# A change to a kernel

A Trainium2 kernel in Tile for eight cores. Each change is traced through the code before it is run; then its result is given, and at the end why.

## The inputs

From the reference program:

~~~python
kernel_name = 'mk_cond_resid_d2_seqx_r2_6e4bb0'
_drawn_inputs = setup_float32
def setup_float32(seed: int=0):
    np.random.seed(seed)
    _w = jnp.asarray
    def _rec_inputs():
        import jax
        import jax.numpy as jnp
        _rk = jax.random.key(0)
        x = -1.528e-05 + 0.9999 * jax.random.normal(jax.random.fold_in(_rk, 1), (128, 128, 512), jnp.float32)
        _lenS = 128 - jax.random.randint(jax.random.fold_in(_rk, 7), (128,), 0, max(1, 128 // 4) + 1, jnp.int32)
        _lenS2 = 128 - jax.random.randint(jax.random.fold_in(_rk, 8), (128,), 0, max(1, 128 // 4) + 1, jnp.int32)
        cond_1024 = -0.00608245 + 1.00131 * jax.random.normal(jax.random.fold_in(_rk, 11), (128, 512), jnp.float32)
        return (x, cond_1024)
    x, cond_1024 = _rec_inputs()
    def _L0_cond_setup():
        import jax, jax.numpy as jnp
        import numpy as np
        LATENT = 512
        key = jax.random.key(0)
        k1, k2, k3, k4 = jax.random.split(key, 4)
        B, T, D = (64, 256, LATENT)
        h_t = jax.random.normal(k1, (B, D), dtype=jnp.float32)
        z = jax.random.normal(k2, (B, T, D), dtype=jnp.float32)
        bound = 1.0 / np.sqrt(2 * D)
        W = jax.random.uniform(k3, (D, 2 * D), minval=-bound, maxval=bound, dtype=jnp.float32)
        b = jax.random.uniform(k4, (D,), minval=-bound, maxval=bound, dtype=jnp.float32)
        alpha = jnp.full((D,), 0.1, dtype=jnp.float32)
        return {'h_t': h_t, 'z': z, 'W': W, 'b': b, 'alpha': alpha}
    _L0_cond_all = _L0_cond_setup()
    _L0_cond_in = {k: v for k, v in _L0_cond_all.items() if k in ('W', 'b', 'alpha')}
    del _L0_cond_all
    def _L1_cond_setup():
        import jax, jax.numpy as jnp
        import numpy as np
        N, T, D, H = (64, 256, 512, 512)
        key = jax.random.key(0)
        k1, k2, k3, k4 = jax.random.split(key, 4)
        x = jax.random.normal(k1, (N, T, D), dtype=jnp.float32)
        h0 = jax.random.normal(k2, (N, H), dtype=jnp.float32)
        Wx = jax.random.normal(k3, (D, H), dtype=jnp.float32) / jnp.sqrt(jnp.float32(D))
        Wh = jax.random.normal(k4, (H, H), dtype=jnp.float32) / jnp.sqrt(jnp.float32(H))
        b = jnp.zeros((H,), dtype=jnp.float32)
        return {'x': x, 'h0': h0, 'Wx': Wx, 'Wh': Wh, 'b': b}
    _L1_cond_all = _L1_cond_setup()
    _L1_cond_in = {k: v for k, v in _L1_cond_all.items() if k in ('Wx', 'Wh', 'b')}
    del _L1_cond_all
    return {'x': x, 'cond_1024': cond_1024, 'L0_cond_W': _L0_cond_in['W'], 'L0_cond_b': _L0_cond_in['b'], 'L0_cond_alpha': _L0_cond_in['alpha'], 'L1_cond_Wx': _L1_cond_in['Wx'], 'L1_cond_Wh': _L1_cond_in['Wh'], 'L1_cond_b': _L1_cond_in['b']}
def setup_float32(seed=0):
    import zlib
    import numpy as np
    out = dict(_drawn_inputs(seed))
    spreads = {'L0_cond_alpha': (0.10000000149011612, 0.6), 'L1_cond_b': (0.0, 0.1)}
    factors = {'L0_cond_b': 26.719}
    for name, (base, spread) in spreads.items():
        noise = np.random.default_rng([zlib.crc32(name.encode()), seed]).standard_normal(out[name].shape)
        drawn = base * np.exp(spread * noise) if base else spread * noise
        out[name] = jnp.asarray(drawn.astype(out[name].dtype))
    for name, factor in factors.items():
        out[name] = (out[name] * factor).astype(out[name].dtype)
    return out
def setup_inputs():
    return {k: jnp.asarray(v).astype(jnp.bfloat16) for k, v in setup_float32(0).items()}
~~~

## The kernel

This version passes the check below.

~~~python
from concourse import bass, mybir
F32 = mybir.dt.float32
BF = mybir.dt.bfloat16
ACTF = mybir.ActivationFunctionType
ALU = mybir.AluOpType
ENG = mybir.EngineType
T = 128
NB = 16
D = 512
B = 16
def input_shard_spec():
    return {
        "x": (("core_a", "core_b", "hbm"), None, None),
        "cond_1024": (("core_a", "core_b", "hbm"), None),
    }
def kernel(tc, ins, outs):
    nc = tc.nc
    out = outs[0]
    x = ins["x"]
    pe, act, dve, pool, sp = nc.tensor, nc.scalar, nc.vector, nc.gpsimd, nc.sync
    pid = nc.sync.partition_id()
    is0 = pid == 0
    from contextlib import ExitStack
    es = ExitStack()
    with es:
        cst = es.enter_context(tc.tile_pool(name="cst", bufs=1))
        recvp = es.enter_context(tc.tile_pool(name="recvp", bufs=1))
        ring = es.enter_context(tc.tile_pool(name="ring", bufs=1))
        ident = cst.tile([128, 128], BF, name="ident")
        wT = [cst.tile([128, 8, 512], BF, name="wT0")][0]
        wx = cst.tile([128, 4, 512], BF, name="wx")
        wh = cst.tile([128, 4, 512], BF, name="wh")
        wnat = cst.tile([128, 4, 1024], BF, name="wnat")
        b0 = cst.tile([128, 512], BF, name="b0")
        b1 = cst.tile([128, 512], BF, name="b1")
        ones = cst.tile([128, 128], BF, name="ones")
        condn = cst.tile([16, 512], BF, name="condn")
        aln = cst.tile([4, 128], BF, name="aln")
        leak4 = cst.tile([128, 4], F32, name="leak4")
        leak = cst.tile([128, 4, 16], F32, name="leak")
        hinit = cst.tile([128, 4, 16], BF, name="hinit")
        sg = [cst.tile([128, 32, 2], F32, name=f"sg{i}") for i in range(2)]
        v = [cst.tile([128, 32, 2], F32, name=f"v{i}") for i in range(2)]
        recv = [recvp.tile([128, 8, 512], BF, name=f"recv{j}") for j in range(NB)]
        def rtile(shape, dt, tag, bufs):
            return ring.tile(shape, dt, name=tag, tag=tag, bufs=bufs)
        xs_t = {}
        def load_x(j):
            t = rtile([128, 512], BF, "xs", 4)
            sp.dma_start(out=t[:], in_=x[:, 8 * j:8 * j + 8, :].rearrange("b t d -> t b d"))
            xs_t[j] = t
        W = ins["L0_cond_W"]
        load_x(0)
        sp.dma_start(out=condn[:], in_=ins["cond_1024"][:, :])
        act.dma_start(out=wnat[:, 0:2, :], in_=W[0:256, :].rearrange("(o p) k -> p o k", p=128))
        sp.dma_start(out=wnat[:, 2:4, :], in_=W[256:512, :].rearrange("(o p) k -> p o k", p=128))
        act.dma_start(out=aln[:], in_=ins["L0_cond_alpha"][:].rearrange("(c p) -> c p", c=4))
        pool.memset(b0[:], 0.0)
        pool.memset(b1[:], 0.0)
        pool.memset(ones[:], 1.0)
        dve.memset(sg[0][:], 0.0)
        dve.memset(sg[1][:], 0.0)
        dve.memset(ident[:], 1.0)
        pool.affine_select(out=ident[:], in_=ident[:], pattern=[[-1, 128]], compare_op=ALU.is_equal,
                           fill=0.0, base=0, channel_multiplier=1)
        sp.dma_start(out=b0[0:1, :], in_=ins["L0_cond_b"][:].rearrange("(o d) -> o d", o=1))
        load_x(1)
        act.dma_start(out=wx[:], in_=ins["L1_cond_Wx"][:, :].rearrange("(k p) o -> p k o", p=128))
        act.dma_start(out=wh[:], in_=ins["L1_cond_Wh"][:, :].rearrange("(k p) o -> p k o", p=128))
        sp.dma_start(out=b1[0:1, :], in_=ins["L1_cond_b"][:].rearrange("(o d) -> o d", o=1))
        load_x(2)
        with tc.tile_pool(name="pro", bufs=4, space=bass.MemoryType.PSUM) as pro:
            pc = pro.tile([128, 4, 16], BF, name="pc", bufs=1)
            for c in range(4):
                pe.transpose(pc[:, c, :], condn[:, 128 * c:128 * c + 128], ident[:16, :16])
            dve.tensor_copy(hinit[:], pc[:])
            pa = pro.tile([128, 4], BF, name="pa", bufs=1)
            pe.transpose(pa[:], aln[:], ident[:4, :4])
            dve.tensor_scalar(leak4[:], pa[:], -1.0, 1.0, ALU.mult, ALU.add)
            for c in range(4):
                dve.tensor_copy(leak[:, c, :], leak4[:, c:c + 1].to_broadcast([128, 16]))
            for kc in (4, 5, 6, 7, 0, 1, 2, 3):
                pt = pro.tile([128, 512], BF, name="pt")
                for o in range(4):
                    pe.transpose(pt[:, 128 * o:128 * o + 128], wnat[:, o, 128 * kc:128 * kc + 128], ident[:])
                (dve.tensor_copy if kc % 2 else act.copy)(wT[:, kc, :], pt[:])
        psum = es.enter_context(tc.tile_pool(name="psum", bufs=1, space=bass.MemoryType.PSUM))
        def ptile(shape, dt, tag, bufs):
            return psum.tile(shape, dt, name=tag, tag=tag, bufs=bufs)
        u_t, w_t, xT_t, ZL_t, H0_t, X1_t, H1_t, tin_t, tout_t, Y_t = ({} for _ in range(10))
        def in_transpose(j, c):
            if c == 0:
                tin_t[j] = ptile([128, 4, 128], BF, "tin", 1)
                xT_t[j] = rtile([128, 4, 8, 16], BF, "xT", 4)
            pe.transpose(tin_t[j][:, c, :], xs_t[j][:, 128 * c:128 * c + 128], ident[:])
        def in_evac(j):
            dve.tensor_copy(xT_t[j][:].rearrange("p c t b -> p c (t b)"), tin_t[j][:])
        def zfill(j):
            ZL_t[j] = rtile([128, 8, 4, 16, 2], F32, "ZL", 3)
            for c in range(4):
                pool.tensor_copy(ZL_t[j][:, :, c, :, 0], xT_t[j][:, c, :, :])
        def proj0(j, i):
            m, r = divmod(i, 5)
            if i == 0:
                u_t[j] = [ptile([128, 8, 2, 16], F32, "uA", 2), ptile([128, 8, 2, 16], F32, "uB", 2)]
            dst = u_t[j][m // 2][:, :, m % 2, :]
            st = (m % 2 == 0 and r == 0)
            if r == 0:
                pe.matmul(dst, b0[:, 128 * m:128 * m + 128], ones[:], start=st, stop=False, skip_group_check=True)
            else:
                k = r - 1
                pe.matmul(dst, wT[:, 4 + k, 128 * m:128 * m + 128], xT_t[j][:, k].rearrange("p t b -> p (t b)"),
                          start=False, stop=False, skip_group_check=True)
        def proj1(q, i):
            j, h = divmod(q, 2)
            m, r = divmod(i, 5)
            if i == 0:
                w_t[q] = ptile([128, 4, 4, 16], F32, "w", 2)
            dst = w_t[q][:, :, m, :]
            st = (i == 0)
            if r == 0:
                pe.matmul(dst, b1[:, 128 * m:128 * m + 128], ones[:, 0:64], start=st, stop=False, skip_group_check=True)
            else:
                k = r - 1
                pe.matmul(dst, wx[:, k, 128 * m:128 * m + 128],
                          X1_t[j][:, k, 4 * h:4 * h + 4, :].rearrange("p t b -> p (t b)"),
                          start=False, stop=False, skip_group_check=True)
        def h0_prev(t, k):
            if t == 0:
                return hinit[:, k, :]
            j, i = divmod(t - 1, 8)
            return H0_t[j][:, k, i, :]
        def h1_prev(t, k):
            if t == 0:
                return hinit[:, k, :]
            j, i = divmod(t - 1, 8)
            return H1_t[j][:, k, i, :]
        def hl(t, half):
            j, i = divmod(t, 8)
            src = hinit[:, 2 * half:2 * half + 2, :] if t == 0 else \
                H0_t[(t - 1) // 8][:, 2 * half:2 * half + 2, (t - 1) % 8, :]
            dve.tensor_tensor(ZL_t[j][:, i, 2 * half:2 * half + 2, :, 1], src, leak[:, 2 * half:2 * half + 2, :], ALU.mult)
        def l0_pe(t):
            j, i = divmod(t, 8)
            for kk in (0, 1):
                for mm in (0, 1):
                    for m in (2 * mm, 2 * mm + 1):
                        for k in (2 * kk, 2 * kk + 1):
                            pe.matmul(u_t[j][mm][:, i, m % 2, :], wT[:, k, 128 * m:128 * m + 128], h0_prev(t, k),
                                      start=False, stop=(k == 3), skip_group_check=True)
        def l0_elem(t):
            j, i = divmod(t, 8)
            if i == 0:
                H0_t[j] = rtile([128, 4, 8, 16], BF, "H0", 3)
            for a in (0, 1):
                act.activation(sg[a][:, :, 1], u_t[j][a][:, i, :, :].rearrange("p c b -> p (c b)"), ACTF.Sigmoid)
                dve.tensor_tensor_scan(v[a][:].rearrange("p n w -> p (n w)"),
                                       sg[a][:].rearrange("p n w -> p (n w)"),
                                       ZL_t[j][:, i, 2 * a:2 * a + 2].rearrange("p c b w -> p (c b w)"),
                                       0.0, ALU.mult, ALU.add)
            for a in (0, 1):
                act.activation(H0_t[j][:, 2 * a:2 * a + 2, i, :], v[a][:, :, 1].rearrange("p (c b) -> p c b", c=2), ACTF.Tanh)
                if t + 1 < T:
                    hl(t + 1, a)
        def x1add(q):
            j, h = divmod(q, 2)
            if h == 0:
                X1_t[j] = rtile([128, 4, 8, 16], BF, "X1", 4)
            s = slice(4 * h, 4 * h + 4)
            pool.tensor_tensor(X1_t[j][:, :, s, :], xT_t[j][:, :, s, :], H0_t[j][:, :, s, :], ALU.add)
        def l1_pe(t):
            q, i = divmod(t, 4)
            for m in range(4):
                for k in range(4):
                    pe.matmul(w_t[q][:, i, m, :], wh[:, k, 128 * m:128 * m + 128], h1_prev(t, k),
                              start=False, stop=(k == 3), skip_group_check=True)
        def l1_act(t):
            q, i = divmod(t, 4)
            j, i8 = divmod(t, 8)
            if i8 == 0:
                H1_t[j] = rtile([128, 4, 8, 16], BF, "H1", 3)
            act.activation(H1_t[j][:, :, i8, :], w_t[q][:, i, :, :], ACTF.Tanh)
        def out_pe(j, c):
            if c == 0:
                tout_t[j] = ptile([128, 512], F32, "tout", 1)
                Y_t[j] = rtile([128, 512], BF, "Y", 3)
            d = tout_t[j][:, 128 * c:128 * c + 128]
            pe.matmul(d, X1_t[j][:, c].rearrange("p t b -> p (t b)"), ident[:], start=(c == 0), stop=False, skip_group_check=True)
            pe.matmul(d, H1_t[j][:, c].rearrange("p t b -> p (t b)"), ident[:], start=False, stop=True, skip_group_check=True)
        def out_evac(j, c):
            s = slice(128 * c, 128 * c + 128)
            dve.tensor_copy(Y_t[j][:, s], tout_t[j][:, s])
        cc = es.enter_context(tc.collective(replica_groups=[list(range(8))], shared_outs=[r[:] for r in recv], sems=NB))
        def send(j):
            inc = cc.remote_dma_broadcast_einops(recv[j][:], Y_t[j][:], remote_sem=cc.sems[j], repeat="R p f -> S p R f")
            cc.wait_inc(cc.sems[j], inc, acquire=[recv[j][:]])
        def store(j):
            for r in range(8):
                sp.dma_start(out=out[16 * r:16 * r + 16, 8 * j:8 * j + 8, :].rearrange("b t d -> t b d"),
                             in_=recv[j][:, r, :], cond=is0)
        with tc.manual_schedule(engines={ENG.PE, ENG.Activation, ENG.DVE, ENG.Pool}):
            for j in (0, 1):
                for c in range(4):
                    in_transpose(j, c)
                in_evac(j)
                zfill(j)
                if j == 0:
                    for i in range(20):
                        proj0(0, i)
            hl(0, 0)
            hl(0, 1)
            LAG = 9
            for t in range(T + 24):
                j, i = divmod(t, 8)
                if i == 0 and j + 3 < NB:
                    load_x(j + 3)
                if t < T:
                    l0_pe(t)
                    l0_elem(t)
                s = t - LAG
                if 0 <= s < T:
                    l1_pe(s)
                    l1_act(s)
                q, qi = divmod(t - 5, 4)
                if 0 <= q < T // 4:
                    for n in range(5 * qi, 5 * qi + 5):
                        proj1(q, n)
                if j + 1 < NB:
                    for n in range((20 * i) // 8, (20 * (i + 1)) // 8):
                        proj0(j + 1, n)
                if j + 2 < NB and i < 4:
                    in_transpose(j + 2, i)
                    if i == 3:
                        in_evac(j + 2)
                        zfill(j + 2)
                if t < T and t % 4 == 3:
                    x1add(t // 4)
                jo, io = divmod(t - LAG - 8, 8)
                if 0 <= jo < NB:
                    if io < 4:
                        out_pe(jo, io)
                        out_evac(jo, io)
                    if io == 4:
                        send(jo)
                        store(jo)
~~~

## The check

Each version is built for the chip and then run in the instruction-level simulator with its race detector on. The run must end, and the outputs must be finite and agree with the reference within bounds. A version can fail by a data race, a semaphore race, a deadlock, NaN or inf, wrong values, a read of memory that it has not written, or a refusal by the build. The simulator fills memory that was never written with NaN and refuses most reads of bytes that still belong to an earlier tile. Tile gives a tile its slot at its first write; tiles of one tag take their slots in the order in which the code first writes them, while other ready work may be reordered; a deadlock over slots is found when the kernel is built. The race detector takes semaphore waits and drains, with what follows from them, as order. Queue order serves between TensorE's matmuls and transposes, except in the row-tile case below; on another engine it does not order a compute instruction's write after an earlier compute instruction's read, whatever the distance. It also counts as data races, when nothing orders them, two engines on one PSUM bank and 32-partition quadrant, reads included; two matmuls from different row tiles of one tiling mode into one bank and quadrant; and two Pool instructions in which different Q7 cores both read or both write the same 16 partitions, the cores being counted from each operand's start partition. A wait on an engine's compute instruction covers its earlier compute instructions. Most reads of SBUF or PSUM bytes last written under another tensor's name are refused, padding included.

## Change 1, to the kernel above

~~~diff
--- before.py
+++ after.py
@@ -8,6 +8,7 @@
 NB = 16
 D = 512
 B = 16
+LAG = 5
 def input_shard_spec():
     return {
         "x": (("core_a", "core_b", "hbm"), None, None),
@@ -26,105 +27,67 @@
         cst = es.enter_context(tc.tile_pool(name="cst", bufs=1))
         recvp = es.enter_context(tc.tile_pool(name="recvp", bufs=1))
         ring = es.enter_context(tc.tile_pool(name="ring", bufs=1))
+        psum = es.enter_context(tc.tile_pool(name="psum", bufs=1, space=bass.MemoryType.PSUM))
         ident = cst.tile([128, 128], BF, name="ident")
-        wT = [cst.tile([128, 8, 512], BF, name="wT0")][0]
+        wT = cst.tile([128, 8, 512], BF, name="wT")
         wx = cst.tile([128, 4, 512], BF, name="wx")
         wh = cst.tile([128, 4, 512], BF, name="wh")
-        wnat = cst.tile([128, 4, 1024], BF, name="wnat")
-        b0 = cst.tile([128, 512], BF, name="b0")
-        b1 = cst.tile([128, 512], BF, name="b1")
-        ones = cst.tile([128, 128], BF, name="ones")
+        wnat = [cst.tile([128, 1024], BF, name=f"wnat{o}") for o in range(4)]
+        zeros = cst.tile([128, 512], BF, name="zeros")
         condn = cst.tile([16, 512], BF, name="condn")
-        aln = cst.tile([4, 128], BF, name="aln")
-        leak4 = cst.tile([128, 4], F32, name="leak4")
+        small = cst.tile([12, 128], BF, name="small")
+        cols = cst.tile([128, 12], F32, name="cols")
         leak = cst.tile([128, 4, 16], F32, name="leak")
+        b1rep = cst.tile([128, 4, 16], F32, name="b1rep")
         hinit = cst.tile([128, 4, 16], BF, name="hinit")
-        sg = [cst.tile([128, 32, 2], F32, name=f"sg{i}") for i in range(2)]
-        v = [cst.tile([128, 32, 2], F32, name=f"v{i}") for i in range(2)]
+        GRP = ((0, 1), (1, 3), (3, 4))
+        sg = [cst.tile([128, 16 * (b - a), 2], F32, name=f"sg{a}") for a, b in GRP]
         recv = [recvp.tile([128, 8, 512], BF, name=f"recv{j}") for j in range(NB)]
+        def ptile(shape, dt, tag, bufs=1):
+            return psum.tile(shape, dt, name=tag, tag=tag, bufs=bufs)
         def rtile(shape, dt, tag, bufs):
             return ring.tile(shape, dt, name=tag, tag=tag, bufs=bufs)
+        u1 = ptile([128, 4, 8, 1, 16], F32, "u1")
+        u2 = ptile([128, 2, 8, 2, 16], F32, "u2")
+        u3 = ptile([128, 4, 8, 1, 16], F32, "u3")
+        def u_blk(g, j):
+            return (u1, u2, u3)[g][:, j % (4, 2, 4)[g]]
+        def u_m(m, j):
+            g, mm = ((0, 0), (1, 0), (1, 1), (2, 0))[m]
+            return u_blk(g, j)[:, :, mm, :]
         xs_t = {}
-        def load_x(j):
+        def load_x(j, eng=None):
             t = rtile([128, 512], BF, "xs", 4)
-            sp.dma_start(out=t[:], in_=x[:, 8 * j:8 * j + 8, :].rearrange("b t d -> t b d"))
+            (eng or sp).dma_start(out=t[:], in_=x[:, 8 * j:8 * j + 8, :].rearrange("b t d -> t b d"))
             xs_t[j] = t
-        W = ins["L0_cond_W"]
-        load_x(0)
-        sp.dma_start(out=condn[:], in_=ins["cond_1024"][:, :])
-        act.dma_start(out=wnat[:, 0:2, :], in_=W[0:256, :].rearrange("(o p) k -> p o k", p=128))
-        sp.dma_start(out=wnat[:, 2:4, :], in_=W[256:512, :].rearrange("(o p) k -> p o k", p=128))
-        act.dma_start(out=aln[:], in_=ins["L0_cond_alpha"][:].rearrange("(c p) -> c p", c=4))
-        pool.memset(b0[:], 0.0)
-        pool.memset(b1[:], 0.0)
-        pool.memset(ones[:], 1.0)
-        dve.memset(sg[0][:], 0.0)
-        dve.memset(sg[1][:], 0.0)
-        dve.memset(ident[:], 1.0)
-        pool.affine_select(out=ident[:], in_=ident[:], pattern=[[-1, 128]], compare_op=ALU.is_equal,
-                           fill=0.0, base=0, channel_multiplier=1)
-        sp.dma_start(out=b0[0:1, :], in_=ins["L0_cond_b"][:].rearrange("(o d) -> o d", o=1))
-        load_x(1)
-        act.dma_start(out=wx[:], in_=ins["L1_cond_Wx"][:, :].rearrange("(k p) o -> p k o", p=128))
-        act.dma_start(out=wh[:], in_=ins["L1_cond_Wh"][:, :].rearrange("(k p) o -> p k o", p=128))
-        sp.dma_start(out=b1[0:1, :], in_=ins["L1_cond_b"][:].rearrange("(o d) -> o d", o=1))
-        load_x(2)
-        with tc.tile_pool(name="pro", bufs=4, space=bass.MemoryType.PSUM) as pro:
-            pc = pro.tile([128, 4, 16], BF, name="pc", bufs=1)
-            for c in range(4):
-                pe.transpose(pc[:, c, :], condn[:, 128 * c:128 * c + 128], ident[:16, :16])
-            dve.tensor_copy(hinit[:], pc[:])
-            pa = pro.tile([128, 4], BF, name="pa", bufs=1)
-            pe.transpose(pa[:], aln[:], ident[:4, :4])
-            dve.tensor_scalar(leak4[:], pa[:], -1.0, 1.0, ALU.mult, ALU.add)
-            for c in range(4):
-                dve.tensor_copy(leak[:, c, :], leak4[:, c:c + 1].to_broadcast([128, 16]))
-            for kc in (4, 5, 6, 7, 0, 1, 2, 3):
-                pt = pro.tile([128, 512], BF, name="pt")
-                for o in range(4):
-                    pe.transpose(pt[:, 128 * o:128 * o + 128], wnat[:, o, 128 * kc:128 * kc + 128], ident[:])
-                (dve.tensor_copy if kc % 2 else act.copy)(wT[:, kc, :], pt[:])
-        psum = es.enter_context(tc.tile_pool(name="psum", bufs=1, space=bass.MemoryType.PSUM))
-        def ptile(shape, dt, tag, bufs):
-            return psum.tile(shape, dt, name=tag, tag=tag, bufs=bufs)
-        u_t, w_t, xT_t, ZL_t, H0_t, X1_t, H1_t, tin_t, tout_t, Y_t = ({} for _ in range(10))
+        w_t, xT_t, ZL_t, H0_t, X1_t, H1_t, YT_t, tin_t, tout_t, Y_t = ({} for _ in range(10))
         def in_transpose(j, c):
             if c == 0:
-                tin_t[j] = ptile([128, 4, 128], BF, "tin", 1)
+                tin_t[j] = ptile([128, 4, 128], BF, "tin")
                 xT_t[j] = rtile([128, 4, 8, 16], BF, "xT", 4)
             pe.transpose(tin_t[j][:, c, :], xs_t[j][:, 128 * c:128 * c + 128], ident[:])
-        def in_evac(j):
-            dve.tensor_copy(xT_t[j][:].rearrange("p c t b -> p c (t b)"), tin_t[j][:])
-        def zfill(j):
-            ZL_t[j] = rtile([128, 8, 4, 16, 2], F32, "ZL", 3)
-            for c in range(4):
-                pool.tensor_copy(ZL_t[j][:, :, c, :, 0], xT_t[j][:, c, :, :])
-        def proj0(j, i):
-            m, r = divmod(i, 5)
-            if i == 0:
-                u_t[j] = [ptile([128, 8, 2, 16], F32, "uA", 2), ptile([128, 8, 2, 16], F32, "uB", 2)]
-            dst = u_t[j][m // 2][:, :, m % 2, :]
-            st = (m % 2 == 0 and r == 0)
-            if r == 0:
-                pe.matmul(dst, b0[:, 128 * m:128 * m + 128], ones[:], start=st, stop=False, skip_group_check=True)
-            else:
-                k = r - 1
-                pe.matmul(dst, wT[:, 4 + k, 128 * m:128 * m + 128], xT_t[j][:, k].rearrange("p t b -> p (t b)"),
-                          start=False, stop=False, skip_group_check=True)
-        def proj1(q, i):
+        def in_evac(j, c, n=1):
+            dve.tensor_copy(xT_t[j][:, c:c + n].rearrange("p c t b -> p c (t b)"), tin_t[j][:, c:c + n, :])
+        def zfill(j, c):
+            if c == 0:
+                ZL_t[j] = rtile([128, 8, 4, 16, 2], F32, "ZL", 3)
+            pool.tensor_copy(ZL_t[j][:, :, c, :, 0], xT_t[j][:, c, :, :])
+        def ubias(j, m):
+            act.activation(u_m(m, j), zeros[:, 0:128].rearrange("p (t b) -> p t b", t=8), ACTF.Identity,
+                           bias=cols[:, 4 + m:5 + m])
+        def proj0(j, m, k):
+            pe.matmul(u_m(m, j), wT[:, 4 + k, 128 * m:128 * m + 128], xT_t[j][:, k],
+                      start=False, stop=False, skip_group_check=True)
+        def wbias(q, h):
+            if h == 0 and q not in w_t:
+                w_t[q] = ptile([128, 4, 4, 16], F32, "w", 2)
+            s = slice(2 * h, 2 * h + 2)
+            dve.tensor_copy(w_t[q][:, s], b1rep[:].unsqueeze(1).to_broadcast([128, 2, 4, 16]))
+        def proj1(q, m, k):
             j, h = divmod(q, 2)
-            m, r = divmod(i, 5)
-            if i == 0:
-                w_t[q] = ptile([128, 4, 4, 16], F32, "w", 2)
-            dst = w_t[q][:, :, m, :]
-            st = (i == 0)
-            if r == 0:
-                pe.matmul(dst, b1[:, 128 * m:128 * m + 128], ones[:, 0:64], start=st, stop=False, skip_group_check=True)
-            else:
-                k = r - 1
-                pe.matmul(dst, wx[:, k, 128 * m:128 * m + 128],
-                          X1_t[j][:, k, 4 * h:4 * h + 4, :].rearrange("p t b -> p (t b)"),
-                          start=False, stop=False, skip_group_check=True)
+            pe.matmul(w_t[q][:, :, m, :], wx[:, k, 128 * m:128 * m + 128],
+                      X1_t[j][:, k, 4 * h:4 * h + 4, :],
+                      start=False, stop=False, skip_group_check=True)
         def h0_prev(t, k):
             if t == 0:
                 return hinit[:, k, :]
@@ -135,61 +98,86 @@
                 return hinit[:, k, :]
             j, i = divmod(t - 1, 8)
             return H1_t[j][:, k, i, :]
-        def hl(t, half):
-            j, i = divmod(t, 8)
-            src = hinit[:, 2 * half:2 * half + 2, :] if t == 0 else \
-                H0_t[(t - 1) // 8][:, 2 * half:2 * half + 2, (t - 1) % 8, :]
-            dve.tensor_tensor(ZL_t[j][:, i, 2 * half:2 * half + 2, :, 1], src, leak[:, 2 * half:2 * half + 2, :], ALU.mult)
-        def l0_pe(t):
-            j, i = divmod(t, 8)
-            for kk in (0, 1):
-                for mm in (0, 1):
-                    for m in (2 * mm, 2 * mm + 1):
-                        for k in (2 * kk, 2 * kk + 1):
-                            pe.matmul(u_t[j][mm][:, i, m % 2, :], wT[:, k, 128 * m:128 * m + 128], h0_prev(t, k),
-                                      start=False, stop=(k == 3), skip_group_check=True)
-        def l0_elem(t):
+        def hl(t):
+            j, i = divmod(t, 8)
+            src = hinit[:] if t == 0 else H0_t[(t - 1) // 8][:, :, (t - 1) % 8, :]
+            dve.tensor_tensor(ZL_t[j][:, i, :, :, 1], src, leak[:], ALU.mult)
+        def mm0(t, k, m):
+            j, i = divmod(t, 8)
+            pe.matmul(u_m(m, j)[:, i, :], wT[:, k, 128 * m:128 * m + 128], h0_prev(t, k),
+                      start=False, stop=False, skip_group_check=True)
+        PH1 = [(0, 0), (0, 1), (0, 2), (0, 3)]
+        PH2 = [(1, 0), (2, 0), (1, 1), (2, 1)]
+        PH3 = [(3, 0), (3, 1), (1, 2), (2, 2), (3, 2), (1, 3), (2, 3), (3, 3)]
+        v3 = None
+        def l0_sig(t):
+            j, i = divmod(t, 8)
+            for g, (a, b) in enumerate(GRP):
+                act.activation(sg[g][:, :, 1], u_blk(g, j)[:, i].rearrange("p c b -> p (c b)"), ACTF.Sigmoid)
+        def l0_scan(t, vt):
+            j, i = divmod(t, 8)
+            for g, (a, b) in enumerate(GRP):
+                dve.tensor_tensor_scan(vt[g][:].rearrange("p n w -> p (n w)"),
+                                       sg[g][:].rearrange("p n w -> p (n w)"),
+                                       ZL_t[j][:, i, a:b].rearrange("p c b w -> p (c b w)"),
+                                       0.0, ALU.mult, ALU.add)
+        def l0_tanh(t, vt):
             j, i = divmod(t, 8)
             if i == 0:
                 H0_t[j] = rtile([128, 4, 8, 16], BF, "H0", 3)
-            for a in (0, 1):
-                act.activation(sg[a][:, :, 1], u_t[j][a][:, i, :, :].rearrange("p c b -> p (c b)"), ACTF.Sigmoid)
-                dve.tensor_tensor_scan(v[a][:].rearrange("p n w -> p (n w)"),
-                                       sg[a][:].rearrange("p n w -> p (n w)"),
-                                       ZL_t[j][:, i, 2 * a:2 * a + 2].rearrange("p c b w -> p (c b w)"),
-                                       0.0, ALU.mult, ALU.add)
-            for a in (0, 1):
-                act.activation(H0_t[j][:, 2 * a:2 * a + 2, i, :], v[a][:, :, 1].rearrange("p (c b) -> p c b", c=2), ACTF.Tanh)
-                if t + 1 < T:
-                    hl(t + 1, a)
-        def x1add(q):
-            j, h = divmod(q, 2)
-            if h == 0:
+            for g, (a, b) in enumerate(GRP):
+                act.activation(H0_t[j][:, a:b, i, :], vt[g][:, :, 1].rearrange("p (c b) -> p c b", c=b - a), ACTF.Tanh)
+        def x1add(a, b):
+            j, i = divmod(a, 8)
+            if i == 0:
                 X1_t[j] = rtile([128, 4, 8, 16], BF, "X1", 4)
-            s = slice(4 * h, 4 * h + 4)
+            s = slice(i, i + b - a)
             pool.tensor_tensor(X1_t[j][:, :, s, :], xT_t[j][:, :, s, :], H0_t[j][:, :, s, :], ALU.add)
         def l1_pe(t):
             q, i = divmod(t, 4)
             for m in range(4):
                 for k in range(4):
                     pe.matmul(w_t[q][:, i, m, :], wh[:, k, 128 * m:128 * m + 128], h1_prev(t, k),
-                              start=False, stop=(k == 3), skip_group_check=True)
+                              start=False, stop=False, skip_group_check=True)
         def l1_act(t):
             q, i = divmod(t, 4)
             j, i8 = divmod(t, 8)
             if i8 == 0:
                 H1_t[j] = rtile([128, 4, 8, 16], BF, "H1", 3)
             act.activation(H1_t[j][:, :, i8, :], w_t[q][:, i, :, :], ACTF.Tanh)
+        def ysum(a, b):
+            j, i = divmod(a, 8)
+            if i == 0:
+                YT_t[j] = rtile([128, 4, 8, 16], BF, "YT", 3)
+            s = slice(i, i + b - a)
+            pool.tensor_tensor(YT_t[j][:, :, s, :], X1_t[j][:, :, s, :], H1_t[j][:, :, s, :], ALU.add)
         def out_pe(j, c):
             if c == 0:
-                tout_t[j] = ptile([128, 512], F32, "tout", 1)
+                tout_t[j] = ptile([128, 4, 128], BF, "tout")
                 Y_t[j] = rtile([128, 512], BF, "Y", 3)
-            d = tout_t[j][:, 128 * c:128 * c + 128]
-            pe.matmul(d, X1_t[j][:, c].rearrange("p t b -> p (t b)"), ident[:], start=(c == 0), stop=False, skip_group_check=True)
-            pe.matmul(d, H1_t[j][:, c].rearrange("p t b -> p (t b)"), ident[:], start=False, stop=True, skip_group_check=True)
+            pe.transpose(tout_t[j][:, c, :], YT_t[j][:, c].rearrange("p t b -> p (t b)"), ident[:])
         def out_evac(j, c):
-            s = slice(128 * c, 128 * c + 128)
-            dve.tensor_copy(Y_t[j][:, s], tout_t[j][:, s])
+            dve.tensor_copy(Y_t[j][:, 128 * c:128 * c + 128], tout_t[j][:, c, :])
+        W = ins["L0_cond_W"]
+        sp.dma_start(out=wnat[0][:], in_=W[0:128, :])
+        act.dma_start(out=wnat[1][:], in_=W[128:256, :])
+        load_x(0)
+        act.dma_start(out=condn[:], in_=ins["cond_1024"][:, :])
+        sp.dma_start(out=wnat[2][:], in_=W[256:384, :])
+        act.dma_start(out=wnat[3][:], in_=W[384:512, :])
+        sp.dma_start(out=small[0:4, :], in_=ins["L0_cond_alpha"][:].rearrange("(c p) -> c p", c=4))
+        act.dma_start(out=small[4:8, :], in_=ins["L0_cond_b"][:].rearrange("(c p) -> c p", c=4))
+        sp.dma_start(out=small[8:12, :], in_=ins["L1_cond_b"][:].rearrange("(c p) -> c p", c=4))
+        load_x(1)
+        act.dma_start(out=wx[:], in_=ins["L1_cond_Wx"][:, :].rearrange("(k p) o -> p k o", p=128))
+        act.dma_start(out=wh[:], in_=ins["L1_cond_Wh"][:, :].rearrange("(k p) o -> p k o", p=128))
+        load_x(2)
+        dve.memset(zeros[:], 0.0)
+        dve.memset(ident[:], 1.0)
+        pool.affine_select(out=ident[:], in_=ident[:], pattern=[[-1, 128]], compare_op=ALU.is_equal,
+                           fill=0.0, base=0, channel_multiplier=1)
+        for g in range(3):
+            dve.memset(sg[g][:], 0.0)
         cc = es.enter_context(tc.collective(replica_groups=[list(range(8))], shared_outs=[r[:] for r in recv], sems=NB))
         def send(j):
             inc = cc.remote_dma_broadcast_einops(recv[j][:], Y_t[j][:], remote_sem=cc.sems[j], repeat="R p f -> S p R f")
@@ -198,48 +186,122 @@
             for r in range(8):
                 sp.dma_start(out=out[16 * r:16 * r + 16, 8 * j:8 * j + 8, :].rearrange("b t d -> t b d"),
                              in_=recv[j][:, r, :], cond=is0)
+        def zero_bank(tile, n=1):
+            for _ in range(n):
+                pe.matmul(tile, zeros[:, 0:128], zeros[:], start=True, stop=False, skip_group_check=True)
         with tc.manual_schedule(engines={ENG.PE, ENG.Activation, ENG.DVE, ENG.Pool}):
-            for j in (0, 1):
-                for c in range(4):
-                    in_transpose(j, c)
-                in_evac(j)
-                zfill(j)
-                if j == 0:
-                    for i in range(20):
-                        proj0(0, i)
-            hl(0, 0)
-            hl(0, 1)
-            LAG = 9
+            zero_bank(u1[:].rearrange("p r t c b -> p (r t c b)"), 5)
+            zero_bank(u2[:].rearrange("p r t c b -> p (r t c b)"), 3)
+            zero_bank(u3[:].rearrange("p r t c b -> p (r t c b)"), 3)
+            ptag = ["w", "tout", "w", "v3"]
+            def wtr(o, hf):
+                n = 2 * o + hf
+                tag = ptag[n % 4]
+                pt = ptile([128, 2, 4, 128], BF, tag, 2 if tag == "w" else 1)
+                for kk in range(4):
+                    pe.transpose(pt[:, 0, kk, :], wnat[o][:, 128 * (4 * hf + kk):128 * (4 * hf + kk) + 128], ident[:])
+                (dve.tensor_copy if hf else act.copy)(wT[:, 4 * hf:4 * hf + 4, 128 * o:128 * o + 128], pt[:, 0])
+            wtr(0, 0)
+            wtr(0, 1)
+            for c in range(4):
+                in_transpose(0, c)
+            in_evac(0, 0, 4)
+            wtr(1, 0)
+            wtr(1, 1)
+            pc = ptile([128, 2, 512], BF, "tin")
+            for c in range(4):
+                pe.transpose(pc[:, 0, 16 * c:16 * c + 16], condn[:, 128 * c:128 * c + 128], ident[:16, :16])
+            pe.transpose(pc[:, 0, 64:76], small[:], ident[:12, :12])
+            dve.tensor_copy(hinit[:].rearrange("p c b -> p (c b)"), pc[:, 0, 0:64])
+            dve.tensor_copy(cols[:], pc[:, 0, 64:76])
+            for m in range(4):
+                ubias(0, m)
+            for c in range(4):
+                zfill(0, c)
+            wtr(2, 0)
+            wtr(2, 1)
+            dve.tensor_scalar(leak[:], cols[:, 0:4].unsqueeze(2).to_broadcast([128, 4, 16]), -1.0, 1.0, ALU.mult, ALU.add)
+            hl(0)
+            wtr(3, 0)
+            wtr(3, 1)
+            for m in range(4):
+                for k in range(4):
+                    proj0(0, m, k)
+            dve.tensor_copy(b1rep[:], cols[:, 8:12].unsqueeze(2).to_broadcast([128, 4, 16]))
+            for q in (0, 1):
+                w_t[q] = ptile([128, 4, 4, 16], F32, "w", 2)
+                zero_bank(w_t[q][:].rearrange("p t m b -> p (t m b)"))
+            for c in range(4):
+                in_transpose(1, c)
+            in_evac(1, 0, 4)
             for t in range(T + 24):
                 j, i = divmod(t, 8)
+                i4 = t % 4
                 if i == 0 and j + 3 < NB:
                     load_x(j + 3)
+                if i4 == 3 and t < T:
+                    x1add(t - 3, t)
+                ev = []
                 if t < T:
-                    l0_pe(t)
-                    l0_elem(t)
-                s = t - LAG
-                if 0 <= s < T:
-                    l1_pe(s)
-                    l1_act(s)
-                q, qi = divmod(t - 5, 4)
-                if 0 <= q < T // 4:
-                    for n in range(5 * qi, 5 * qi + 5):
-                        proj1(q, n)
-                if j + 1 < NB:
-                    for n in range((20 * i) // 8, (20 * (i + 1)) // 8):
-                        proj0(j + 1, n)
-                if j + 2 < NB and i < 4:
-                    in_transpose(j + 2, i)
-                    if i == 3:
-                        in_evac(j + 2)
-                        zfill(j + 2)
-                if t < T and t % 4 == 3:
-                    x1add(t // 4)
-                jo, io = divmod(t - LAG - 8, 8)
-                if 0 <= jo < NB:
-                    if io < 4:
-                        out_pe(jo, io)
-                        out_evac(jo, io)
-                    if io == 4:
-                        send(jo)
-                        store(jo)
+                    for km in PH1:
+                        mm0(t, *km)
+                c = i // 2
+                if i % 2 == 0 and j + 2 < NB:
+                    in_transpose(j + 2, c)
+                    ev.append(lambda j=j, c=c: in_evac(j + 2, c))
+                if i % 2 == 1 and j >= 2 and j - 2 < NB:
+                    out_pe(j - 2, c)
+                    ev.append(lambda j=j, c=c: out_evac(j - 2, c))
+                if i4 in (2, 3):
+                    q = t // 4
+                    if q < T // 4:
+                        ev.append(lambda q=q, h=i4 - 2: wbias(q, h))
+                if t < T:
+                    for km in PH2 + PH3:
+                        mm0(t, *km)
+                    v3 = ptile([128, 16, 2], F32, "v3")
+                    vt = [rtile([128, 16, 2], F32, "v1", 1), rtile([128, 32, 2], F32, "v2", 1), v3]
+                    l0_sig(t)
+                    if j + 1 < NB and i in (0, 1, 4, 5):
+                        ubias(j + 1, (0, 1, 4, 5).index(i))
+                    l0_scan(t, vt)
+                    l0_tanh(t, vt)
+                    if ev:
+                        ev.pop(0)()
+                    if t + 1 < T:
+                        hl(t + 1)
+                for e in ev:
+                    e()
+                if t > 0 and i4 == 0 and t <= T:
+                    x1add(t - 1, t)
+                def l1():
+                    s = t - LAG
+                    if 0 <= s < T:
+                        l1_pe(s)
+                        l1_act(s)
+                def fill():
+                    if i4 in (0, 1):
+                        q = t // 4 - 1
+                        if 0 <= q < T // 4:
+                            for m in (2 * i4, 2 * i4 + 1):
+                                for k in range(4):
+                                    proj1(q, m, k)
+                    elif j + 1 < NB:
+                        m = (2, 3, 6, 7).index(i)
+                        for k in range(4):
+                            proj0(j + 1, m, k)
+                if i4 == 1:
+                    fill()
+                    l1()
+                else:
+                    l1()
+                    fill()
+                if j + 1 < NB and i4 in (0, 2):
+                    zfill(j + 1, i // 2)
+                q = t // 4 - 2
+                if 0 <= q < T // 4 and i4 in (1, 3):
+                    a = 4 * q + (0 if i4 == 1 else 2)
+                    ysum(a, a + 2)
+                if i == 7 and j >= 2 and j - 2 < NB:
+                    send(j - 2)
+                    store(j - 2)
~~~

### Trace

1. The diff by hunk.
 - `LAG` becomes a module constant, 9 to 5.
 - The constants change: `wnat` is four tiles, `zeros` replaces `ones`/`b0`/`b1`, `small`/`cols`/`b1rep` are new, and `sg` splits in three.
 - PSUM gets one pool: `u1`, `u2`, `u3`, and tags `tin`, `w` (2), `tout`, `v3`.
 - Biases move from matmuls to ACT (`ubias`) and DVE (`wbias`) writes.
 - The scan output goes to `v1`, `v2` in SBUF and `v3` in PSUM.
 - The output sum moves to Pool (`ysum`, tag `YT`), followed by a PE transpose.
 - The loads are reordered.
 - `zero_bank`, a new prologue and a new loop order are added.

2. PSUM space. `u1` is 4·8·1·16 = 512 fp32, one bank. `u2` is 2·8·2·16 = 512, and `u3` is 512. With `tin` 1, `w` 2, `tout` 1 and `v3` 1, the count is 8 banks of 8. It fits exactly. SBUF holds `recv` at 128 KiB, about 28 KiB of constants and about 37 KiB of ring, which is well under the roughly 208 KiB limit.

3. Does a bias written by ACT survive the matmuls that follow with `start=False`? The Trainium skill's PSUM page says ACT and DVE writes leave the written bits alone, and that a matmul without the first flag adds only where the bit is set. So the bits must be set beforehand. `zero_bank(u1...)` uses `start=True` over 512 columns, and no later transpose or `start=True` touches `u1`, `u2` or `u3`. `ubias` for m=0..3 runs at i=0,1,4,5, and `proj0(j+1, m, ·)` at i=2,3,6,7. Each bias precedes its matmuls, and the block of j+1 is not the block being read (`j % 4`, `j % 2`). This closes.

4. The same question for `w`. The tag's two slots serve `wtr` n=0,2,4,6 with transposes, which leave the bits clear or undefined. They are then claimed by `w_t[0]` and `w_t[1]`, each followed by `zero_bank(w_t[q][:].rearrange("p t m b -> p (t m b)"))`. `w_t[2]` gets its first write in `wbias(2, 0)` at t=10. The last read of `w_t[0]` is `l1_act(3)` at t=8, so the slot is free. `wbias` covers `0:2` and `2:4`, which is all 256 columns under the new name, before `proj1(2, …)` at t=12. At t=13, i4=1, `fill()` precedes `l1()`, so m=2,3 are projected before step 8 reads. The logic holds provided `zero_bank` did its work.

5. Operand shapes of `zero_bank`: `pe.matmul(tile, zeros[:, 0:128], zeros[:], start=True, ...)`. `zeros` is `[128, 512]`, so the moving operand always streams 512 columns. For `u1`, `u2` and `u3` the output has 512 columns and matches. For `w_t[q]` the tile is `[128, 4, 4, 16]`: 4·4·16 = 256. The output pattern therefore names 256 columns while the moving operand supplies 512. Does another line narrow it? The parameter `n=1` is only a repeat count, and the moving slice is fixed at `zeros[:]`.

6. Could the mismatch be legal? The Trainium skill's TensorE page says a matmul computes `lhsT.T @ rhs`. With `lhsT` `[128,128]` and `rhs` `[128,512]` that product is `[128,512]`, which a 256-column destination does not hold. Every other matmul printed matches its counts: `proj1` writes `[128,4,16]` from 4·16 columns, `proj0` `[128,8,16]` from 8·16, and `mm0` and `l1_pe` 16 from 16. This call happens on every schedule, at q=0 and q=1, during tracing. The builder's check itself is not printed.

7. L0 recurrence. `sg[g][:, :, 0]` stays 0 from the memset, and ACT fills column 1. The scan takes `ZL` column 0 as z and column 1 as leak·h, so the odd states are sigmoid·z + leak·h. `v3` is fp32, so the DVE write to PSUM has a 4-byte dtype. Column 1 of `v3` is written before `l0_tanh` reads it. The groups (0,1),(1,3),(3,4) match the u_m table. No fault here.

8. `x1add` pieces. At t=3, `x1add(0, 3)` covers columns 0..2, and at t=4 `x1add(3, 4)` covers column 3 before `proj1(0, …)` in the same trip. At t=7 and 8 columns 4..6 and 7 follow. At t=128 `x1add(127, 128)` is admitted by `t <= T`, and `proj1(31, …)` runs at t=128 and 129. All four columns exist when read.

9. `ysum` and output. For q=0, `ysum(0, 2)` falls at t=9, after `l1_act(0)` at t=5 and `l1_act(1)` at t=6. `ysum(2, 4)` falls at t=11, after `l1_act(3)` at t=8. `YT_t[0]` is complete at t=15, and `out_pe(0, 0)` is at t=17. `Y_t[0]` is complete at t=23, where `send(0)` comes after the `ev` items. The last is j=17, i=7, t=143, inside `T + 24` = 152. Every output block is sent.

10. Ring and input order. `zfill(j+1, c)` at i=0,2,4,6 reads `xT_t[j+1]`, evacuated one block earlier (`xT_t[1]` in the prologue). `hl(8)` at t=7 writes `ZL_t[1]`, claimed at t=0. `xT` with four slots reuses j-2 at block j+2 of the name order, after its last `x1add`. No wait points forward.

11. Prologue tags. `wtr` cycles `w`, `tout`, `w`, `v3`, each evacuated before reuse. `pc` takes `tin` after `in_evac(0, 0, 4)`. `small` rows 0:12 come from three DMAs before `pe.transpose(pc[:, 0, 64:76], small[:], ident[:12, :12])`, with 12 an even count at byte 128. `cols` precedes `ubias`, `leak` and `b1rep`. Each new name has a writer before its reader.

12. Bank conflicts. PE writes, ACT reads and bias writes share `u1`..`u3`, and PE, DVE and ACT share `w`. `u1`..`u3` are each one named tile and a `w` bank holds one tile at a time, so tracked same-bank dependencies between engines order them within a tile, and the wait at slot reuse orders one `w` tile after the other.

13. Weighing. Races, stale reads, slot cycles and values close on the printed lines. One place does not: the 512-column moving operand against the 256-column `w_t[q]` output in `zero_bank`, met while the kernel is being traced, ahead of any run. The forecast is a refusal by the build; the remaining chance of a pass lies in the matmul builder accepting unequal counts.

Verdict before the run: the build refuses it (chance of passing: 30 in 100).

### Result

The version was refused by the build.

~~~text
AssertionError: matmul output free dimension mismatch: expected 512 (rhs free dimension), but got 256
~~~

## Trying a fix

Step 5 already found this. The message's "expected 512" is the width of the fixed moving operand `zeros[:]` in `zero_bank`; "got 256" is the output of `w_t[q]`, 4·4·16 columns. The repair must match the moving width to each destination while keeping `start=True` on all 256 accumulator columns.

~~~diff
--- before.py
+++ after.py
@@ -187,7 +187,7 @@
                 sp.dma_start(out=out[16 * r:16 * r + 16, 8 * j:8 * j + 8, :].rearrange("b t d -> t b d"),
                              in_=recv[j][:, r, :], cond=is0)
-        def zero_bank(tile, n=1):
+        def zero_bank(tile, n=1, width=512):
             for _ in range(n):
-                pe.matmul(tile, zeros[:, 0:128], zeros[:], start=True, stop=False, skip_group_check=True)
+                pe.matmul(tile, zeros[:, 0:128], zeros[:, 0:width], start=True, stop=False, skip_group_check=True)
         with tc.manual_schedule(engines={ENG.PE, ENG.Activation, ENG.DVE, ENG.Pool}):
             zero_bank(u1[:].rearrange("p r t c b -> p (r t c b)"), 5)
@@ -231,5 +231,5 @@
             for q in (0, 1):
                 w_t[q] = ptile([128, 4, 4, 16], F32, "w", 2)
-                zero_bank(w_t[q][:].rearrange("p t m b -> p (t m b)"))
+                zero_bank(w_t[q][:].rearrange("p t m b -> p (t m b)"), width=256)
             for c in range(4):
                 in_transpose(1, c)
~~~

The two `w` calls now stream 256 columns into 256; the three `u` calls keep 512. One `start=True` clears the bank's bits and sets those of every column that later `w` tiles use, so the DVE biases are still added to. No space or slot count changes. What remains is a hidden fault in the loop, which the build had not reached: a bias write beside matmuls, or a broadcast form. The slot order recounts cleanly, so a pass is more likely than not. Chance of passing: 77 in 100.

The patched version passed the check.

The passing run confirms the cause, and the check found no further fault in the loop, which the failing build had not reached; the patched version was not run on a chip. The patch cures the fault: each clearing call now matches its destination and still sets the written bits of every `w` column. It adds no order and gives up no part of the change. The `u1`, `u2` and `u3` calls needed no mending.

## Why change 1 failed

The rule is that the output of an ordinary matmul must have as many columns as its moving operand; only FP8 DoubleRow, not used here, streams two moving elements per output column. The message states it, and it agrees with the Trainium skill's TensorE page, where a matmul computes `lhsT.T @ rhs`.

Before the change no separate clearing matmul existed. The first bias matmul of each `w` tile carried `start=st` and streamed `ones[:, 0:64]` into a destination of 4·16 columns, so the counts agreed.

On a chip. The build refuses this version, so no program exists and nothing reaches a chip.

The trace in hindsight. The forecast was right. Step 5 decided it, by setting the output's column count against the fixed width of `zeros[:]`; step 6 carried it to every schedule.

The check itself is in no printed line, as step 6 says ("The builder's check itself is not printed"), so the refusal was inferred from the product's shape. The message settles that doubt.

The steps that closed on races, slots, order and values agree with the pass of the patched version, which differs from the failing one only in the width. That includes step 4's condition, "provided `zero_bank` did its work". No second fault showed.

To carry over. When a change adds a helper that clears PSUM tiles by matmul and calls it on tiles of different sizes, compare the moving operand's column count with the output's flattened count at each call. One call that fits says nothing of the next.
